# A change to a kernel

A Trainium2 kernel in Tile. Each change is traced through the code before it is run; then its result is given, and at the end why.

## The inputs

From the reference program:

~~~python
kernel_name = 'mk_sandwich_d1_jaxref_r4_72d827'
_drawn_inputs = setup_inputs
def setup_inputs(seed: int=0):
    np.random.seed(seed)
    _w = jnp.asarray
    def _L0_attn_setup():
        import jax, jax.numpy as jnp
        import numpy as np
        D_MODEL = 256
        NUM_HEADS = 16
        D_H = D_MODEL // NUM_HEADS
        BATCH, SEQ = (4, 512)
        key = jax.random.key(seed)
        kx, kq, kk, kv, ko = jax.random.split(key, 5)
        sigma = (2.0 / (D_MODEL + D_MODEL)) ** 0.5
        def trunc(k):
            return jax.random.truncated_normal(k, -3.0, 3.0, (D_MODEL, D_MODEL), dtype=jnp.float32) * sigma
        return {'x': jax.random.normal(kx, (BATCH, SEQ, D_MODEL), dtype=jnp.float32), 'Wq': trunc(kq), 'Wk': trunc(kk), 'Wv': trunc(kv), 'Wo': trunc(ko)}
    _L0_attn_in = _L0_attn_setup()
    def _L0_ffn_setup():
        import jax, jax.numpy as jnp
        import numpy as np
        ALPHA = 1.702
        LIMIT = 7.0
        TOP_K = 2
        key = jax.random.key(seed)
        ks = jax.random.split(key, 4)
        B, S, H, E, I = (2, 256, 256, 8, 512)
        return {'hidden_states': jax.random.normal(ks[0], (B, S, H), jnp.float32), 'router_weight': jax.random.normal(ks[1], (E, H), jnp.float32), 'router_bias': jnp.zeros((E,), jnp.float32), 'gate_up_proj': jax.random.normal(ks[2], (E, H, 2 * I), jnp.float32) * 0.02, 'gate_up_bias': jnp.zeros((E, 2 * I), jnp.float32), 'down_proj': jax.random.normal(ks[3], (E, I, H), jnp.float32) * 0.02, 'down_bias': jnp.zeros((E, H), jnp.float32)}
    _L0_ffn_in = _L0_ffn_setup()
    _d = {'L0_attn_x': _L0_attn_in['x'], 'L0_attn_Wq': _L0_attn_in['Wq'], 'L0_attn_Wk': _L0_attn_in['Wk'], 'L0_attn_Wv': _L0_attn_in['Wv'], 'L0_attn_Wo': _L0_attn_in['Wo'], 'L0_ffn_router_weight': _L0_ffn_in['router_weight'], 'L0_ffn_router_bias': _L0_ffn_in['router_bias'], 'L0_ffn_gate_up_proj': _L0_ffn_in['gate_up_proj'], 'L0_ffn_gate_up_bias': _L0_ffn_in['gate_up_bias'], 'L0_ffn_down_proj': _L0_ffn_in['down_proj'], 'L0_ffn_down_bias': _L0_ffn_in['down_bias']}
    _x0 = _d['L0_attn_x']
    _d['L0_attn_x'] = jax.random.normal(jax.random.fold_in(jax.random.key(seed), 1), (8, 1024, 256), dtype=_x0.dtype)
    del _x0
    return _d
def setup_inputs(seed=0):
    import zlib
    import numpy as np
    out = dict(_drawn_inputs(seed))
    spreads = {'L0_ffn_router_bias': (0.0, 0.486),
     'L0_ffn_gate_up_bias': (0.0, 0.1),
     'L0_ffn_down_bias': (0.0, 0.1)}
    factors = {}
    for name, (base, spread) in spreads.items():
        noise = np.random.default_rng([zlib.crc32(name.encode()), seed]).standard_normal(out[name].shape)
        drawn = base * np.exp(spread * noise) if base else spread * noise
        out[name] = jnp.asarray(drawn.astype(out[name].dtype))
    for name, factor in factors.items():
        out[name] = (out[name] * factor).astype(out[name].dtype)
    return out
~~~

## The kernel

This version passes the check below. Parts that the changes do not touch are left out, as marked.

~~~python
import itertools
from collections import deque
from contextlib import ExitStack
import concourse.bass as bass
import concourse.tile as tile
from concourse import mybir
from concourse.bass import ds, ts
from concourse.masks import make_identity
from concourse._compat import with_exitstack
F32 = mybir.dt.float32
AF = mybir.ActivationFunctionType
ALU = mybir.AluOpType
AX = mybir.AxisListType
PSUM = bass.MemoryType.PSUM
P = 128
EPS = 1e-5
NEG = -3.0e38
ALPHA = 1.702
LIMIT = 7.0
def piece(pe=0.0, dve=0.0, act=0.0, pool=0.0, after=0):
    return (pe, dve, act, pool), after
class Job:
    def __init__(self, gen, now):
        self.gen = gen
        self._next(now)
    def _next(self, now):
        got = next(self.gen, None)
        self.done = got is None
        if not self.done:
            self.cost, after = got
            self.ready = now + after
    def run(self, now):
        self._next(now)
def lockstep(*gens):
    live = list(gens)
    while live:
        for g in list(live):
            if next(g, "end") == "end":
                live.remove(g)
# ... lines 40 to 55 left out
):
    nc = tc.nc
    B, S, D = x.shape
    H = 16
    DH = D // H
    HS = 32
    HG = P // HS
    NG = H // HG
    VS = DH + 1
    KT = D // P
    NB = S // P
    QC = 512
    NC = S // QC
    E = router_w.shape[0]
    FF = down.shape[1]
    FT = FF // P
    TB = 512
    NT = B * S // TB
    NTB = TB // P
    I32 = mybir.dt.int32
    TOPK = 2
    TS = 256
    TN = TS // P
    R = B * S + TS
    ROWS = E * R + TS
    FULL = B * S * TOPK // TS
    HALVES = E
    NTILES = FULL + HALVES
    SURE = HALVES - 3
    EARLY = 16
    BETWEEN = [FULL - 8, FULL - 6]
    FREE = NT - 3
    SOON = NT - 1
    EACH = TB * TOPK // TS
    due_at = [min(max(EACH * (n + 1) + 5, EARLY), FULL - 1) for n in range(SOON)]
    const = ctx.enter_context(tc.tile_pool(name="const", bufs=1))
    small = ctx.enter_context(tc.tile_pool(name="small", bufs=4))
    dram = ctx.enter_context(tc.tile_pool(name="dram", bufs=1, space=bass.MemoryType.DRAM))
    x1_dram = [
        dram.tile([P, NTB, D], F32, tag=f"x1d{t}", name=f"x1d{t}") for t in range(NT)
    ]
    XD = D + 2
    xs_dram = dram.tile([ROWS, XD], F32, name="xsd")
    NOWHERE = B * S * TOPK + NTILES * (TS + 1)
    yt_dram = dram.tile([NOWHERE + TB * TOPK, D], F32, name="ytd")
    bias_dram = dram.tile([E, P, 2 * FT + D], F32, name="biasd")
    x_t = x.rearrange("b (t n p) d -> (b t) p n d", p=P, n=NTB)
    out_t = out.rearrange("b (t n p) d -> (b t) p n d", p=P, n=NTB)
    ident = const.tile([P, P], F32, name="ident")
    make_identity(nc, ident)
    nhalf_seg = const.tile([P, NTB + 1], F32, name="nhalf_seg")
    nhalf, seg_e = nhalf_seg[:, :NTB], nhalf_seg[:, NTB:]
    nc.gpsimd.memset(nhalf, -0.5)
    cmask = const.tile([P, QC], F32, name="cmask")
# ... lines 110 to 114 left out
    lower = const.tile([P, NTB, E, E], F32, name="lower")
# ... lines 116 to 120 left out
    upper = const.tile([P, NTB, E, E], F32, name="upper")
# ... lines 122 to 126 left out
    before = const.tile([P, P], F32, name="before")
# ... lines 128 to 132 left out
    ones = const.tile([P, P], F32, name="ones")
    nc.gpsimd.memset(ones, 1.0)
    region = const.tile([P, NTB, E], F32, name="region")
# ... lines 136 to 139 left out
    zeros = const.tile([P, TN, XD], F32, name="zeros")
# ... lines 141 to 145 left out
    place = const.tile([P, NTB], F32, name="place")
# ... lines 147 to 150 left out
    wT = {
        name: const.tile([P, KT, D], F32, name=f"w{name}T") for name in ("q", "k", "v", "o")
    }
    rw32 = const.tile([P, KT, HS], F32, name="rw32")
    nc.gpsimd.memset(rw32, 0.0)
    rbias = const.tile([P, NTB, E], F32, name="rbias")
    slots = const.tile([P, NT, TOPK, NTB], I32, name="slots")
    chosen_w = const.tile([P, NT, TOPK, NTB], F32, name="chosen_w")
    counts = const.tile([P, NT + 1, E], F32, name="counts")
    nc.gpsimd.memset(counts, 0.0)
    routed = []
    mixed = const.tile([P, NT + 2], I32, name="mixed")
# ... lines 163 to 166 left out
    itile = const.tile([P, NTILES], F32, name="itile")
    def count_up(ramp):
        nc.gpsimd.iota(
            ramp, pattern=[[1, NTILES]], base=0, channel_multiplier=0,
            allow_small_or_imprecise_dtypes=True,
        )
# ... lines 173 to 178 left out
    xp = ctx.enter_context(tc.tile_pool(name="xload", bufs=3))
    XS = TN * XD
    IN_X = NB * D // (TN * D)
    def x_buffer(name):
        return xp.tile([P, IN_X * XS], F32, tag="x", name=name)
    def load_x(b):
        xt = x_buffer(f"x_{b}")[:, : NB * D].rearrange("p (n d) -> p n d", n=NB)
        for t in range(NB // NTB):
            nc.sync.dma_start(out=xt[:, ts(t, NTB), :], in_=x_t[b * (NB // NTB) + t])
        return xt
    xs = {0: load_x(0)}
    fixed, loose = [], []
    free = [True]
    def in_order(put, scatter=False):
        if free[0]:
            return
        for before_it in fixed if scatter else fixed + loose:
            tc.add_manual_dep(
                put.ins, before_it,
                mybir.DependencyInfo(mybir.DependencyClass.NoSync, mybir.DependencyReason.DATA),
                reason="order of the source",
            )
        if scatter:
            loose.append(put.ins.name)
        else:
            fixed[:], loose[:] = [put.ins.name], []
    def apart(put, group):
        tc.declare_no_dep(put.ins, group=group, reason="scatters to different rows")
        tc.add_to_no_dep_group(group, put.ins)
    def ahead_of(load, group):
        tc.add_to_no_dep_group(group, load.ins)
    def loaded(ap, most, engine=mybir.EngineType.SP):
        return nc.values_load(
            ap, engines=[engine], min_val=0, max_val=most,
            skip_runtime_bounds_check_because="tables made on the chip from counts of tokens",
        )
    def slot_rows(at, n=TN):
        return xs_dram[ds(at, n * P), :].rearrange("(n p) d -> p n d", p=P)
    def blocks(i):
        return TN if i < FULL else 1
    def fill_tails():
        tail = small.tile([P, E], F32, tag="tail", name="tail")
        nc.vector.tensor_tensor(tail, counts[:, NT, :], region[:, 0, :], ALU.add)
        itail = small.tile([P, E], I32, tag="itail", name="itail")
        nc.vector.tensor_copy(itail, tail)
        for e in range(E):
            at = loaded(itail[0:1, e : e + 1], E * R)
            apart(nc.sync.dma_start(out=slot_rows(at), in_=zeros), "xs")
    LATE = 4
    tables = {
        n: const.tile([1, 2, NTILES], I32, name=f"table{n}") for n in (NT - LATE, NT)
    }
    regions = {
        n: const.tile([P, NTILES], F32, name=f"regions{n}") for n in (NT - LATE, NT)
    }
    known = set()
    taken = const.tile([P, E], F32, name="taken")
    of_e = const.tile([P, E], F32, name="of_e")
    nc.vector.tensor_scalar(of_e, region[:, 0, :], 1.0 / R, seg_e, ALU.mult, ALU.is_equal)
    def table(nr):
        yield piece(dve=0.8)
        first_ones = nr < NT
        log = TS.bit_length() - 1
        ni = tp.tile([P, NT + 1, E], I32, tag="ni", name=f"ni_{nr}")
        fi = tp.tile([P, E], I32, tag="fi", name=f"fi_{nr}")
# ... lines 244 to 248 left out
        else:
            spare = tp.tile([P, KT, QC], F32, tag="aT0", name=f"spare_{nr}")
# ... lines 251 to 265 left out
        yield piece(dve=0.6)
        nf = tp.tile([P, NT + 1, E], F32, tag="nf", name=f"nf_{nr}")
        nc.vector.tensor_copy(nf, ni)
        yield piece(dve=0.7)
# ... lines 270 to 286 left out
        new = tp.tile([P, NT, E], F32, tag="new", name=f"new_{nr}")
        nc.vector.tensor_tensor(new, nf[:, 1:, :], nf[:, :NT, :], ALU.subtract)
        if first_ones:
            nc.vector.memset(new[:, nr:, :], 0.0)
        yield piece(pe=0.6, dve=0.2, after=3 if first_ones else 5)
        ps = bank(P, 3)
# ... lines 293 to 299 left out
        seg = tp.tile([P, 3], F32, tag="seg", name=f"seg_{nr}")
        nc.vector.tensor_copy(seg, ps)
        yield piece(pe=0.3, dve=0.9, after=2)
        ps = bank(P, 3)
        nc.tensor.matmul(ps[:, 0:2], lhsT=before, rhs=seg[:, 0:2], start=True, stop=True)
        if not first_ones:
            nc.tensor.matmul(ps[:, 2:3], lhsT=ones, rhs=seg[:, 0:1], start=True, stop=True)
        ends = tp.tile([P, 2], F32, tag="ends", name=f"ends_{nr}")
# ... lines 308 to 320 left out
        at = tp.tile([P, 1], F32, tag="at", name=f"at_{nr}")
# ... lines 322 to 326 left out
        yield piece(dve=1.0)
        mine = tp.tile([P, NTILES], F32, tag="mine", name=f"mine_{nr}")
# ... lines 329 to 332 left out
        two = tp.tile([P, 2, NTILES], F32, tag="two", name=f"two_{nr}")
# ... lines 334 to 346 left out
        yield piece(pe=0.5, dve=0.6, after=2 if first_ones else 5)
        ps = bank(P, 2, NTILES)
        nc.tensor.matmul(
            ps.rearrange("o k i -> o (k i)"), lhsT=ones,
            rhs=two.rearrange("p k i -> p (k i)"), start=True, stop=True,
# ... lines 352 to 357 left out
        if first_ones:
            yield piece(dve=0.9)
            some = tp.tile([P, 1], F32, tag="some", name=f"some_{nr}")
# ... lines 361 to 364 left out
            each = tp.tile([P, E], F32, tag="each", name=f"each_{nr}")
            nc.vector.tensor_scalar(each, of_e, some, None, ALU.mult)
            yield piece(pe=0.3, dve=0.2, after=1)
            ps = bank(P, E)
            nc.tensor.matmul(ps, lhsT=ones, rhs=each, start=True, stop=True)
            nc.vector.tensor_copy(taken, ps)
        known.add(nr)
# ... lines 372 to 430 left out
    def ln_steps(src, nb):
        st = small.tile([P, NTB, 6], F32, tag="st", name="st")
        mv = small.tile([P, NTB, 2], F32, tag="mv", name="mv")
# ... lines 434 to 437 left out
        yield piece(dve=0.2)
        ve = small.tile([P, NTB], F32, tag="ve", name="ve")
# ... lines 440 to 442 left out
        yield piece(pool=1.1, after=1)
        rstd = small.tile([P, NTB], F32, tag="rstd", name="rstd")
        in_order(nc.gpsimd.tensor_tensor(rstd[:, :nb], ve[:, :nb], nhalf[:, :nb], ALU.pow))
        return mv, rstd
    def ln_stats(src, nb):
        steps = ln_steps(src, nb)
        while True:
            try:
                next(steps)
            except StopIteration as end:
                return end.value
    def ln_apply(dst, src, mv, rstd, n, engine=None):
        put = (engine or nc.vector).tensor_scalar(
            dst, src, mv[:, n, 0:1], rstd[:, n : n + 1], ALU.subtract, ALU.mult
        )
        if engine is nc.gpsimd:
            in_order(put)
    tp = ctx.enter_context(tc.tile_pool(name="tables", bufs=1))
    ap2 = ctx.enter_context(tc.tile_pool(name="attn2", bufs=2))
    ps_b = ctx.enter_context(tc.tile_pool(name="ps_b", bufs=1, space=PSUM))
    banks = deque(ps_b.tile([P, 2 * D], F32, name=f"bank{i}") for i in range(3))
    def bank(parts, *free):
        at = banks[0]
        banks.rotate(-1)
        size = 1
        for n in free:
            size *= n
        at = at[:parts, :size]
        if len(free) == 2:
            return at.rearrange("p (a b) -> p a b", b=free[1])
        if len(free) == 3:
            return at.rearrange("p (a b c) -> p a b c", b=free[1], c=free[2])
        return at
    with ExitStack() as attn:
        ap0 = attn.enter_context(tc.tile_pool(name="attn0", bufs=1))
        ap1 = attn.enter_context(tc.tile_pool(name="attn1", bufs=1))
        ap3 = attn.enter_context(tc.tile_pool(name="attn3", bufs=2))
        ptp = attn.enter_context(tc.tile_pool(name="pt", bufs=3))
        ps_a = attn.enter_context(tc.tile_pool(name="ps_a", bufs=2, space=PSUM))
        ps_v = attn.enter_context(tc.tile_pool(name="ps_v", bufs=1, space=PSUM))
        NU = 3
        vps, qPs, kPs = [], [], []
        uns, xnTs = {}, {}
        for i in range(2):
            vps.append(ap1.tile([P, NB, H * VS + HS - VS], F32, name=f"vpad{i}"))
        for i in range(NU):
            qPs.append(ap1.tile([P, S], F32, name=f"qP{i}"))
            kPs.append(ap1.tile([P, S], F32, name=f"kP{i}"))
        mxs = [ap1.tile([P, HG, NB, 3], F32, name=f"mx{i}") for i in range(2)]
        nm = ap1.tile([P, HS], F32, name="nm")
        def fill(i):
            in_order(nc.gpsimd.memset(qPs[i], 0.0))
            in_order(nc.gpsimd.memset(kPs[i], 1.0))
        def turn_x(b, t, xn, kt):
            ps = bank(P, NTB, P)
            for n in range(NTB):
                nc.tensor.transpose(ps[:, n, :], xn[:, n, ts(kt, P)], ident)
            nc.scalar.copy(xnTs[b][:, kt, ts(t, TB)], ps.rearrange("p n c -> p (n c)"))
        def weights(name, wr, kt):
            ps = bank(P, KT, P)
            for ot in range(KT):
                nc.tensor.transpose(ps[:, ot, :], wr[:, ot, ts(kt, P)], ident)
            nc.scalar.activation(
                wT[name][:, kt, :], ps.rearrange("p t o -> p (t o)"), AF.Copy,
                scale=DH**-0.5 if name == "q" else 1.0,
            )
        def begin():
# ... lines 510 to 513 left out
            ):
                wr[name] = ap2.tile([P, KT, D], F32, tag=tag, name=f"wr_{name}")
                queue.dma_start(out=wr[name], in_=w.rearrange("(t p) i -> p t i", p=P))
            wr["r"] = ap2.tile([E, D], F32, tag="xT", name="rwr")
            nc.scalar.dma_start(out=wr["r"], in_=router_w)
            wr["gub"] = ap2.tile([E * 2 * FT, P], F32, tag="xT", name="gubr")
# ... lines 520 to 525 left out
            xnTs[0] = ap0.tile([P, KT, S], F32, tag="xnT", name="xnT_0")
            steps = [ln_steps(xt[:, ts(t, NTB), :], NTB) for t in range(NC)]
            def all_of(gen):
                while True:
                    try:
                        next(gen)
                    except StopIteration as end:
                        return end.value
            def apply(t, mv, rstd):
                shift = small.tile([P, NTB], F32, tag="shift", name="shift")
# ... lines 536 to 539 left out
                xn = ap3.tile([P, NTB, D], F32, tag="xn", name=f"xn_0_{t}")
# ... lines 541 to 550 left out
            for name in ("q", "k"):
                uns[0, 0, name] = ap0.tile(
# ... lines 553 to 582 left out
        def others(wr):
# ... lines 584 to 596 left out
            ps = bank(P, KT, E)
            for kt in range(KT):
                nc.tensor.transpose(ps[:, kt, :], rwr[:, ts(kt, P)], ident[:E, :E])
            nc.vector.tensor_copy(rw32[:, :, :E], ps)
            yield piece(pe=0.2, dve=0.4)
            ps = bank(P, E * 2 * FT)
            nc.tensor.transpose(ps, gubr, ident[: E * 2 * FT, : E * 2 * FT])
            bias = ap2.tile([P, E, 2 * FT], F32, tag="lgT", name="bias")
            nc.vector.tensor_copy(bias, ps.rearrange("p (e c) -> p e c", e=E))
# ... lines 606 to 613 left out
        def prep(b):
            xt = xs[b]
            xnT = ap0.tile([P, KT, S], F32, tag="xnT", name=f"xnT_{b}")
            xnTs[b] = xnT
            for t in range(NB // NTB):
                mv, rstd = yield from ln_steps(xt[:, ts(t, NTB), :], NTB)
                xn = ap3.tile([P, NTB, D], F32, tag="xn", name=f"xn_{b}_{t}")
# ... lines 621 to 626 left out
        def values(b):
            xnT = xnTs[b]
            for n2 in range(NB // 2):
                yield piece(pe=1.75, act=0.6, after=0 if n2 else 1)
                ps = bank(P, 2, D)
                for k in range(2):
# ... lines 633 to 643 left out
        def project_chunk(b, g2, name, c):
            ps = bank(P, QC)
            for kt in range(KT):
                nc.tensor.matmul(
                    ps, lhsT=wT[name][:, kt, ts(g2, P)], rhs=xnTs[b][:, kt, ts(c, QC)],
                    start=(kt == 0), stop=(kt == KT - 1),
                )
            nc.scalar.copy(uns[b, g2, name][:, ts(c, QC)], ps)
        def project(b, g2):
            for name in ("q", "k"):
                uns[b, g2, name] = ap0.tile(
                    [P, S], F32, tag=f"un{name}{g2}", name=f"un{name}_{b}_{g2}"
                )
                for c in range(NC):
                    yield piece(pe=1.75, act=0.6, after=0 if c else 1)
                    project_chunk(b, g2, name, c)
        def spread(u, cols=slice(0, S)):
            b, g = divmod(u, NG)
            row = qPs[u % NU].rearrange("(h r) (a n s) -> h r a n s", r=HS, n=TN, s=D)
            for a in range(S // (TN * D) if u >= NU else 0):
                nc.sync.dma_start(out=row[:, DH, a], in_=zeros[:HG, :, :D])
            for name, dsts in (("q", qPs), ("k", kPs)):
                for hh in range(HG):
                    nc.sync.dma_start(
                        out=dsts[u % NU][ds(hh * HS, DH), cols],
                        in_=uns[b, g // 2, name][ds((g % 2 * HG + hh) * DH, DH), cols],
                    )
        n = QC // P
        assert n == 4 and NC == 2
        WHOLE, EDGE, TWO = range(3)
        STEPS = []
# ... lines 675 to 685 left out
        K = len(STEPS)
        def maxima_tiles(u):
# ... lines 688 to 691 left out
            def rows(c):
# ... lines 693 to 697 left out
                nmT = ap2.tile([HS, P], F32, tag="nmT", name=f"nmT_{u}_{c}")
# ... lines 699 to 712 left out
            def of_two(k):
                (i, _, w), (i2, _, _) = STEPS[k][1]
                return slice(i, i2 + 1, i2 - i), w == P
            def pair_of_heads(k, pair):
                kind, tiles, _ = STEPS[k]
                ps = ps_a.tile([P, 2, QC], F32, tag="a", name=f"sa_{u}_{k}_{pair}")
                def scores(hh, part):
                    if part == len(tiles):
                        return
                    i, c, w = tiles[part]
                    at = sum(t[2] for t in tiles[:part])
                    r = ds((2 * pair + hh) * HS, HS)
                    nc.tensor.matmul(
                        ps[:, hh, ds(at, w)], lhsT=qP[r, ts(i, P)], rhs=kP[r, ds(c * QC, w)],
                        start=True, stop=True,
                    )
                def reduce():
# ... lines 730 to 740 left out
                    else:
                        both, short = of_two(k)
                        if k not in edges:
                            edges[k] = ap2.tile(
# ... lines 745 to 760 left out
            def counted_off(k):
                for c in {i // n for i, _, _ in STEPS[k][1]}:
                    left[c] -= 1
                    if not left[c]:
                        rows_of[u, c] = start(urgent, rows(c))
            def masked_edges(k):
                d = edges.pop(k)
                yield piece(pool=1.25)
                in_order(nc.gpsimd.affine_select(
                    out=d, in_=d, compare_op=ALU.is_ge, fill=NEG,
                    base=0, pattern=[[0, HG], [0, 2], [-1, P]], channel_multiplier=1,
                ))
                yield piece(dve=1.2, after=1)
                nc.vector.tensor_reduce(mx[:, :, of_two(k)[0], 1], d, AX.X, ALU.max)
                counted_off(k)
            def done(k):
                if k in edges:
                    start(urgent, masked_edges(k))
                else:
                    counted_off(k)
            return pair_of_heads, done
        def values_tiles(u):
            b, g = divmod(u, NG)
            qP, kP, vp = qPs[u % NU], kPs[u % NU], vps[b % 2]
            state, avs_of, begun = {}, {}, set()
            def parts(k):
                at = 0
                for c, j, off in STEPS[k][2]:
                    yield c, j, off, at
                    at += QC - off
            def pair_of_heads(k, pair):
                if k not in state:
                    state[k] = ptp.tile([P, HG, QC], F32, tag="pT", name=f"pT_{u}_{k}")
                pT = state[k]
                if u == B * NG - 1 and pair:
                    both = ps_a.tile([P, 2, QC], F32, tag="a", name=f"sb_{u}_{k}_{pair}")
                    into = [both[:, hh, :] for hh in range(2)]
                else:
                    into = [bank(P, QC) for hh in range(2)]
                half = QC // 2
                def pieces(hh, part):
                    c, j, off, at = list(parts(k))[part]
                    if hh and len(STEPS[k][2]) == 1:
                        return [(c, j, off, at, half), (c, j, off + half, at + half, half)]
                    return [(c, j, off, at, QC - off)]
                def scores(hh, part):
                    if part == len(STEPS[k][2]):
                        return
                    r = ds((2 * pair + hh) * HS, HS)
                    for c, j, off, at, w in pieces(hh, part):
                        nc.tensor.matmul(
                            into[hh][:, ds(at, w)], lhsT=kP[r, ts(j, P)],
                            rhs=qP[r, ds(c * QC + off, w)],
                            start=True, stop=True,
                        )
                def exps():
                    if u == B * NG - 1 and pair:
                        nc.scalar.activation(pT[:, ts(pair, 2), :], both, AF.Exp)
                        return
                    for at in range(2):
                        nc.scalar.activation(
                            pT[:, 2 * pair, ts(at, half)], into[0][:, ts(at, half)], AF.Exp
                        )
                    nc.scalar.activation(pT[:, 2 * pair + 1, :], into[1], AF.Exp)
                return scores, exps
            def masked(k):
                if STEPS[k][0] == WHOLE:
                    return
                for c, j, off, at in parts(k):
                    d = state[k][:, :, ds(at, P)]
                    in_order(nc.gpsimd.affine_select(
                        out=d, in_=d, compare_op=ALU.is_ge, fill=0.0,
                        base=0, pattern=[[0, HG], [1, P]], channel_multiplier=-1,
                    ))
            def weighted(k, half):
                pT = state[k]
                lo, hi = half * QC // 2, (half + 1) * QC // 2
                for c, j, off, at in parts(k):
# ... lines 839 to 841 left out
                    if c not in begun:
                        avs_of[c] = ps_v.tile([P, QC], F32, tag="v", name=f"av_{u}_{c}")
# ... lines 844 to 855 left out
                    if last:
                        avs = ap2.tile([P, QC], F32, tag="avs", name=f"avs_{u}_{c}")
# ... lines 858 to 864 left out
        def normalize(u, c, avs):
            b, g = divmod(u, NG)
            if (b, c) not in aTs:
                pool, tag = (ap2, "aT") if b % 2 else (tp, f"aT{c}")
                aTs[b, c] = pool.tile([P, KT, QC], F32, tag=tag, name=f"aT_{b}_{c}")
            yield piece(dve=0.6)
            ph = avs.rearrange("p (s r) -> p s r", r=HS)
            rec = ap2.tile([P, QC // HS], F32, tag="rec", name=f"rec_{u}_{c}")
# ... lines 873 to 878 left out
            avn = ap2.tile([P, QC], F32, tag="avs", name=f"avn_{u}_{c}")
# ... lines 880 to 888 left out
        def finish(b, c):
# ... lines 890 to 895 left out
            y = ap2.tile([P, NTB, D], F32, tag="y", name=f"y_{b}_{c}")
            for n2 in range(NTB // 2):
                yield piece(pe=1.75, act=0.6, after=0 if n2 else 2)
                ps = bank(P, 2, D)
                for k in range(2):
# ... lines 901 to 926 left out
        def normed(dst, src):
            mv, rstd = yield from ln_steps(src, NTB)
            yield piece(dve=0.2, after=2)
            shift = small.tile([P, NTB], F32, tag="shift", name="shift")
# ... lines 931 to 941 left out
        def route(t, x1, last):
            xn = ap2.tile([P, NTB, XD], F32, tag="xn2", name=f"xn2_{t}")
# ... lines 944 to 952 left out
            xT = ap2.tile([P, KT, TB], F32, tag="xT", name=f"xT_{t}")
            for kt in range(KT):
                yield piece(pe=0.5, act=0.6, after=0 if kt else 2)
                ps = bank(P, NTB, P)
                for n in range(NTB):
                    nc.tensor.transpose(ps[:, n, :], xn[:, n, ts(kt, P)], ident)
                nc.scalar.copy(xT[:, kt, :], ps.rearrange("p n c -> p (n c)"))
            yield piece(pe=0.6, act=0.3, after=1 + 2 * more)
            ps = bank(P, P)
# ... lines 962 to 967 left out
            lgT = ap2.tile([P, P], F32, tag="lgT", name=f"lgT_{t}")
            nc.scalar.copy(lgT, ps)
            yield piece(pe=0.2, dve=0.2, after=1 + more)
            lps = bank(P, NTB, HS)
            nc.tensor.transpose(lps.rearrange("p n r -> p (n r)"), lgT, ident)
            lg = ap2.tile([P, NTB, E], F32, tag="lg", name=f"lg_{t}")
            nc.vector.tensor_tensor(lg, lps[:, :, :E], rbias, ALU.add)
            yield piece(dve=0.4)
            mx = small.tile([P, NTB], F32, tag="lmx", name="lmx")
# ... lines 977 to 981 left out
            sc = ap2.tile([P, NTB, E], F32, tag="sc", name=f"sc_{t}")
# ... lines 983 to 986 left out
            sm = small.tile([P, NTB], F32, tag="lsm", name="lsm")
# ... lines 988 to 993 left out
            rank = ap2.tile([P, NTB, E], F32, tag="rank", name=f"rank_{t}")
            s_j = sc.unsqueeze(2).to_broadcast([P, NTB, E, E])
            s_e = sc.unsqueeze(3).to_broadcast([P, NTB, E, E])
            gt = ap2.tile([P, NTB, E, E], F32, tag="gt", name=f"gt_{t}")
            ge = ap2.tile([P, NTB, E, E], F32, tag="ge", name=f"ge_{t}")
# ... lines 999 to 1007 left out
            is_r = ap2.tile([P, TOPK, NTB, E], F32, tag="is_r", name=f"is_r_{t}")
            chosen = ap2.tile([P, NTB, E], F32, tag="chosen", name=f"chosen_{t}")
# ... lines 1010 to 1013 left out
            cps = bank(P, 2, NTB, E)
            for k, m in enumerate((before, ones)):
                nc.tensor.matmul(
                    cps[:, k].rearrange("p n e -> p (n e)"), lhsT=m,
                    rhs=chosen.rearrange("p n e -> p (n e)"), start=True, stop=True,
                )
            counted = ap2.tile([P, 2, NTB, E], F32, tag="counted", name=f"counted_{t}")
            nc.vector.tensor_copy(counted, cps)
            yield piece(dve=1.5)
            slot = ap2.tile([P, NTB, E], F32, tag="slot", name=f"slot_{t}")
# ... lines 1024 to 1027 left out
            for n in range(NTB):
                nc.vector.tensor_tensor(slot[:, n, :], slot[:, n, :], so_far, ALU.add)
                after = counts[:, nth + 1, :]
                if n + 1 < NTB:
                    after = small.tile([P, E], F32, tag="after", name="after")
                nc.vector.tensor_tensor(after, so_far, counted[:, 1, n, :], ALU.add)
                so_far = after
            for of, dst in ((slot, slots), (sc, chosen_w)):
                yield piece(dve=0.6)
                pick = ap2.tile([P, TOPK, NTB, E], F32, tag="pick", name=f"pick_{t}")
# ... lines 1038 to 1040 left out
                if dst is slots:
                    sf = ap2.tile([P, TOPK, NTB], F32, tag="sf", name=f"sf_{t}")
# ... lines 1043 to 1050 left out
            first_of = ap2.tile([P, NTB, E], F32, tag="rank", name=f"first_{t}")
            nc.vector.tensor_tensor(first_of, is_r[:, 0], region, ALU.mult)
            nc.vector.tensor_reduce(xn[:, :, D + 1], first_of, AX.X, ALU.add)
            for r in range(TOPK):
                for n in range(NTB):
                    yield piece(pool=1.1, after=0 if n or r else 1)
                    put = nc.gpsimd.indirect_dma_start(
                        out=xs_dram[:, :],
                        out_offset=bass.IndirectOffsetOnAxis(ap=slots[:, t, r, n : n + 1], axis=0),
# ... lines 1060 to 1072 left out
        def start(kind, gen):
            job = Job(gen, now)
            kind.append(job)
            return job
        def emit(kind, job):
            job.run(now)
            if job.done:
                kind.remove(job)
        def candidates():
            for kind in (urgent, due[:1], back):
                for job in list(kind):
                    yield (due if kind is not urgent and kind is not back else kind), job
        def earn(*us):
            for i, more in enumerate(us):
                credit[i] = min(credit[i] + more, 1.3 if i == 3 else 0.9)
        def affordable(least, most):
            for kind, job in candidates():
                if job.ready <= now and least <= job.cost[0] <= most and all(
                    not cost or has >= 0 or (kind is urgent and not i)
                    for i, (cost, has) in enumerate(zip(job.cost, credit))
                ):
                    return kind, job
        def spend(least=0.0, most=9.0):
            found = affordable(least, most)
            if found:
                kind, job = found
                found = job.cost
                for i, cost in enumerate(job.cost):
                    credit[i] -= cost
                emit(kind, job)
            return found
        def pump(*us, most=9.0):
            nonlocal now
            earn(*us)
            while True:
                got = spend(most=most)
                if not got:
                    break
                if got[0] >= 0.3 and most <= 1.0:
                    most = min(most, 0.29)
            now += 1
        def finish_by(*jobs):
            while not all(job.done for job in jobs):
                emit(due, due[0])
        def finish_all():
            while urgent or due or back:
                for kind, job in candidates():
                    emit(kind, job)
        early = {}
        def load_early():
            flat = x_buffer("early")
            for i in range(IN_X):
                early[i] = flat[:, ts(i, XS)].rearrange("p (n d) -> p n d", n=TN)
                at = loaded(tables[NT - LATE][:, 1, i : i + 1], E * R)
                ahead_of(nc.sync.dma_start(out=early[i], in_=slot_rows(at)), "xs")
        DELAY = 2
# ... lines 1129 to 1227 left out
    def pool(name, bufs, **where):
        return ctx.enter_context(
            tc.tile_pool(name=name, bufs=bufs, reuse_waits="tile", **where)
        )
# ... lines 1232 to 1237 left out
    def load_tile(i):
# ... lines 1239 to 1241 left out
        if xs_sb is None:
            at = loaded(tab[:, 1, i : i + 1], E * R)
            xs_sb = m4.tile([P, TN, XD], F32, tag="xs", name=f"xs_{i}")
# ... lines 1245 to 1248 left out
        wg = m3.tile([P, KT, 2 * FF], F32, tag="wg", name=f"wg_{i}")
# ... lines 1250 to 1252 left out
        bs = m4.tile([P, 2 * FT + D], F32, tag="bs", name=f"bs_{i}")
# ... lines 1254 to 1256 left out
        wd = m4.tile([P, FT, D], F32, tag="wd", name=f"wd_{i}")
# ... lines 1258 to 1261 left out
    places = m1.tile([P, NTILES, TN], I32, name="places")
    def turned(i, xs_sb):
        ps = ps_x.tile([P, KT, TS], F32, tag="x", name=f"xtps_{i}")
        nb = blocks(i)
        for kt in range(KT):
            for n in range(nb):
                nc.tensor.transpose(ps[:, kt, ts(n, P)], xs_sb[:, n, ts(kt, P)], ident)
        xT = m2.tile([P, KT, TS], F32, tag="xsT", name=f"xsT_{i}")[:, :, : nb * P]
        nc.scalar.copy(xT, ps[:, :, : nb * P])
        far = m4.tile([P, TN], F32, tag="far", name=f"far_{i}")[:, :nb]
        xs_sb = xs_sb[:, :nb, :]
        nc.vector.tensor_scalar(
            far, xs_sb[:, :, D], float(B * S * TOPK), float(i * (TS + 1)), ALU.is_ge, ALU.mult
        )
        nc.vector.scalar_tensor_tensor(
            far, xs_sb[:, :, D + 1], regions[NT - LATE if i < EARLY else NT][:, i : i + 1], far,
            ALU.not_equal, ALU.add,
        )
        nc.vector.tensor_tensor(places[:, i, :nb], far, xs_sb[:, :, D], ALU.add)
        return xT
    def quarter(i, f, xT, wg, bs, act):
        w = blocks(i) * P
        ps = ps_gu.tile([P, 2, TS], F32, tag="gu", name=f"gu_{i}_{f}")
        for half in range(2):
# ... lines 1286 to 1294 left out
        gt = m3.tile([P, TS], F32, tag="gate", name=f"gate_{i}_{f}")[:, :w]
        nc.vector.tensor_scalar(gt, ps[:, 0, :w], bs[:, f : f + 1], LIMIT, ALU.add, ALU.min)
        sg = m3.tile([P, TS], F32, tag="sig", name=f"sig_{i}_{f}")[:, :w]
        nc.scalar.activation(sg, gt, AF.Sigmoid, scale=ALPHA)
        up = m3.tile([P, TS], F32, tag="up", name=f"up_{i}_{f}")[:, :w]
# ... lines 1300 to 1305 left out
        def product():
            nc.vector.scalar_tensor_tensor(
                act[:, f, :w], up, 1.0 - LIMIT, sg, ALU.max, ALU.mult
            )
        return product
    def lower_half(i, act, wd, bs, final=False):
        nb = blocks(i)
        y = m4.tile([P, TN, D], F32, tag="ys", name=f"ys_{i}")
        if final:
            pss = [
                ps_gu.tile([P, 1, D], F32, tag="gu", name=f"dn_{i}_{n}") for n in range(TN)
            ]
        else:
            ps = bank(P, TN, D)
            pss = [ps[:, n : n + 1, :] for n in range(TN)]
        for n in range(nb):
            for f in range(FT):
# ... lines 1323 to 1329 left out
        if not final:
            nc.vector.tensor_tensor(
                y[:, :nb], ps[:, :nb],
                bs[:, 2 * FT :].unsqueeze(1).to_broadcast([P, nb, D]), ALU.add,
            )
        for n in range(nb):
            put = nc.gpsimd.indirect_dma_start(
                out=yt_dram[:, :],
                out_offset=bass.IndirectOffsetOnAxis(ap=places[:, i, n : n + 1], axis=0),
# ... lines 1339 to 1344 left out
    def both(r, final=False, own=None):
        t = routed[r]
        def like(pool, tag, name):
            return (own or pool).tile([P, NTB, D], F32, tag=tag, name=f"{name}_{t}")
        x1 = like(ap2, "y", "x1")
        nc.sync.dma_start(out=x1, in_=x1_dram[t])
        if own:
            yy = own.tile([P, NTB * TOPK * D], F32, tag="yy", name=f"yy_{t}")
# ... lines 1353 to 1355 left out
        def results(at):
            return yt_dram[ds(at, TB * TOPK), :].rearrange(
                "(p n r) d -> p n r d", p=P, n=NTB
            )
        of = results(t * TB * TOPK)
# ... lines 1361 to 1364 left out
            def load(rows):
                ahead_of(nc.sync.dma_start(out=yy, in_=rows), "yt")
# ... lines 1367 to 1374 left out
        st = small.tile([P, NTB, 6], F32, tag="st", name="st")
        mv = small.tile([P, NTB, 2], F32, tag="mv", name="mv")
        ve = small.tile([P, NTB], F32, tag="ve", name="ve")
        rstd = small.tile([P, NTB], F32, tag="rstd", name="rstd")
        shift = small.tile([P, NTB], F32, tag="shift", name="shift")
        size = NTB // 2 if final else NTB
# ... lines 1381 to 1421 left out
    def tile_alone(i):
        xs_sb, wg, bs, wd = load_tile(i)
        xT = turned(i, xs_sb)
        act = m2.tile([P, FT, TS], F32, tag="act", name=f"act_{i}")
        last = None
# ... lines 1427 to 1432 left out
        for _ in lower_half(i, act, wd, bs):
            pass
    AHEAD = 2
    engines = mybir.EngineType
    with tc.manual_schedule(engines={engines.PE, engines.DVE, engines.Activation}):
        free[0] = False
        loads = {0: load_tile(0)}
        for i in range(IN_X, 2 * IN_X):
            at = loaded(tables[NT - LATE][:, 1, i : i + 1], E * R)
            early[i] = m4.tile([P, TN, XD], F32, tag="xs", name=f"xs_{i}")
# ... lines 1443 to 1446 left out
        behind, left = None, None
        waiting = deque()
        ready = 0
        ends = deque()
        def an_end(i):
            if ends and i >= ends[0][0]:
                stepped.add(ends[0][1])
                if next(ends[0][1], "end") == "end":
                    ends.popleft()
        stepped = set()
        order = []
# ... lines 1458 to 1463 left out
        for nth, i in enumerate(order):
# ... lines 1465 to 1471 left out
            act = m2.tile([P, FT, TS], F32, tag="act", name=f"act_{i}")
            for f in range(FT):
# ... lines 1474 to 1487 left out
                if f == 2:
                    if nth + 1 < len(order):
                        then = order[nth + 1]
                        xTs[then] = turned(then, loads[then][0])
                    if behind:
                        for _ in behind:
                            pass
# ... lines 1495 to 1498 left out
            ):
                waiting.append(ready)
                ready += 1
            if waiting and len(ends) < 2:
                work = both(waiting.popleft())
                next(work)
                wait = 2 if full < FULL - 3 else 1.5 if full < FULL - 1 else 1.625
# ... lines 1506 to 1508 left out
        for _ in behind:
# ... lines 1510 to 1530 left out
        free[0] = True
_INS = [
# ... lines 1533 to 1536 left out
_OUTS = [((8, 1024, 256), "float32")]
def kernel(**inputs):
# ... lines 1539 to 1545 left out
    for name in _INS:
        a = _np.ascontiguousarray(inputs[name])
        arrays[f"in_{name}_dram"] = a
        args.append(
            nc.dram_tensor(
# ... lines 1551 to 1553 left out
    for i, (shape, dtype) in enumerate(_OUTS):
        dt = _mybir.dt.from_np(_np.dtype(dtype))
        args.append(nc.dram_tensor(f"out_{i}_dram", shape, dt, kind="ExternalOutput").ap())
# ... lines 1557 to 1559 left out
    got = tuple(r.results[0][f"out_{i}_dram"] for i in range(len(_OUTS)))
    return got[0]
~~~

## The check

Each version is built for the chip and then run in the instruction-level simulator with its race detector on. The run must end, and the outputs must be finite and agree with the reference within bounds. A version can fail by a data race, a semaphore race, a deadlock, NaN or inf, wrong values, a read of memory that it has not written, or a refusal by the build. The simulator fills memory that was never written with NaN and refuses most reads of bytes that still belong to an earlier tile. Tile gives a tile its slot at its first write; tiles of one tag take their slots in the order in which the code first writes them, while other ready work may be reordered; a deadlock over slots is found when the kernel is built. The race detector takes semaphore waits and drains, with what follows from them, as order. Queue order serves between TensorE's matmuls and transposes, except in the row-tile case below; on another engine it does not order a compute instruction's write after an earlier compute instruction's read, whatever the distance. It also counts as data races, when nothing orders them, two engines on one PSUM bank and 32-partition quadrant, reads included; two matmuls from different row tiles of one tiling mode into one bank and quadrant; and two Pool instructions in which different Q7 cores both read or both write the same 16 partitions, the cores being counted from each operand's start partition. A wait on an engine's compute instruction covers its earlier compute instructions. Most reads of SBUF or PSUM bytes last written under another tensor's name are refused, padding included.

## Change 1, to the kernel above

~~~diff
--- before.py
+++ after.py
@@ -289,7 +289,7 @@
         if first_ones:
             nc.vector.memset(new[:, nr:, :], 0.0)
         yield piece(pe=0.6, dve=0.2, after=3 if first_ones else 5)
-        ps = bank(P, 3)
+        ps = ps_b.tile([P, 3], F32, tag="b", name=f"segps_{nr}")
         if first_ones:
             odd = new
         for k, v in enumerate((new, odd, nf[:, :NT, :])):
@@ -300,7 +300,7 @@
         seg = tp.tile([P, 3], F32, tag="seg", name=f"seg_{nr}")
         nc.vector.tensor_copy(seg, ps)
         yield piece(pe=0.3, dve=0.9, after=2)
-        ps = bank(P, 3)
+        ps = ps_b.tile([P, 3], F32, tag="b", name=f"firstps_{nr}")
         nc.tensor.matmul(ps[:, 0:2], lhsT=before, rhs=seg[:, 0:2], start=True, stop=True)
         if not first_ones:
             nc.tensor.matmul(ps[:, 2:3], lhsT=ones, rhs=seg[:, 0:1], start=True, stop=True)
@@ -345,7 +345,7 @@
             )
         nc.vector.tensor_scalar(two[:, 0, :], mine, seg_e, None, ALU.mult)
         yield piece(pe=0.5, dve=0.6, after=2 if first_ones else 5)
-        ps = bank(P, 2, NTILES)
+        ps = ps_b.tile([P, 2, NTILES], F32, tag="b", name=f"tabps_{nr}")
         nc.tensor.matmul(
             ps.rearrange("o k i -> o (k i)"), lhsT=ones,
             rhs=two.rearrange("p k i -> p (k i)"), start=True, stop=True,
@@ -365,7 +365,7 @@
             each = tp.tile([P, E], F32, tag="each", name=f"each_{nr}")
             nc.vector.tensor_scalar(each, of_e, some, None, ALU.mult)
             yield piece(pe=0.3, dve=0.2, after=1)
-            ps = bank(P, E)
+            ps = ps_b.tile([P, E], F32, tag="b", name=f"takenps_{nr}")
             nc.tensor.matmul(ps, lhsT=ones, rhs=each, start=True, stop=True)
             nc.vector.tensor_copy(taken, ps)
         known.add(nr)
@@ -459,20 +459,7 @@
             in_order(put)
     tp = ctx.enter_context(tc.tile_pool(name="tables", bufs=1))
     ap2 = ctx.enter_context(tc.tile_pool(name="attn2", bufs=2))
-    ps_b = ctx.enter_context(tc.tile_pool(name="ps_b", bufs=1, space=PSUM))
-    banks = deque(ps_b.tile([P, 2 * D], F32, name=f"bank{i}") for i in range(3))
-    def bank(parts, *free):
-        at = banks[0]
-        banks.rotate(-1)
-        size = 1
-        for n in free:
-            size *= n
-        at = at[:parts, :size]
-        if len(free) == 2:
-            return at.rearrange("p (a b) -> p a b", b=free[1])
-        if len(free) == 3:
-            return at.rearrange("p (a b c) -> p a b c", b=free[1], c=free[2])
-        return at
+    ps_b = ctx.enter_context(tc.tile_pool(name="ps_b", bufs=3, space=PSUM))
     with ExitStack() as attn:
         ap0 = attn.enter_context(tc.tile_pool(name="attn0", bufs=1))
         ap1 = attn.enter_context(tc.tile_pool(name="attn1", bufs=1))
@@ -494,12 +481,12 @@
             in_order(nc.gpsimd.memset(qPs[i], 0.0))
             in_order(nc.gpsimd.memset(kPs[i], 1.0))
         def turn_x(b, t, xn, kt):
-            ps = bank(P, NTB, P)
+            ps = ps_b.tile([P, NTB, P], F32, tag="b", name=f"xps_{b}_{t}_{kt}")
             for n in range(NTB):
                 nc.tensor.transpose(ps[:, n, :], xn[:, n, ts(kt, P)], ident)
             nc.scalar.copy(xnTs[b][:, kt, ts(t, TB)], ps.rearrange("p n c -> p (n c)"))
         def weights(name, wr, kt):
-            ps = bank(P, KT, P)
+            ps = ps_b.tile([P, KT, P], F32, tag="b", name=f"wps_{name}_{kt}")
             for ot in range(KT):
                 nc.tensor.transpose(ps[:, ot, :], wr[:, ot, ts(kt, P)], ident)
             nc.scalar.activation(
@@ -594,12 +581,12 @@
                     yield piece(pe=0.3, act=0.45)
                     weights(name, wr[name], kt)
             yield piece(pe=0.3, dve=0.2)
-            ps = bank(P, KT, E)
+            ps = ps_b.tile([P, KT, E], F32, tag="b", name="rps")
             for kt in range(KT):
                 nc.tensor.transpose(ps[:, kt, :], rwr[:, ts(kt, P)], ident[:E, :E])
             nc.vector.tensor_copy(rw32[:, :, :E], ps)
             yield piece(pe=0.2, dve=0.4)
-            ps = bank(P, E * 2 * FT)
+            ps = ps_b.tile([P, E * 2 * FT], F32, tag="b", name="gubps")
             nc.tensor.transpose(ps, gubr, ident[: E * 2 * FT, : E * 2 * FT])
             bias = ap2.tile([P, E, 2 * FT], F32, tag="lgT", name="bias")
             nc.vector.tensor_copy(bias, ps.rearrange("p (e c) -> p e c", e=E))
@@ -628,7 +615,7 @@
             xnT = xnTs[b]
             for n2 in range(NB // 2):
                 yield piece(pe=1.75, act=0.6, after=0 if n2 else 1)
-                ps = bank(P, 2, D)
+                ps = ps_b.tile([P, 2, D], F32, tag="b", name=f"vps_{b}_{n2}")
                 for k in range(2):
                     for kt in range(KT):
                         nc.tensor.matmul(
@@ -642,7 +629,7 @@
                     ps.rearrange("p n (h d) -> p n h d", d=DH),
                 )
         def project_chunk(b, g2, name, c):
-            ps = bank(P, QC)
+            ps = ps_b.tile([P, QC], F32, tag="b", name=f"pj{name}_{b}_{g2}_{c}")
             for kt in range(KT):
                 nc.tensor.matmul(
                     ps, lhsT=wT[name][:, kt, ts(g2, P)], rhs=xnTs[b][:, kt, ts(c, QC)],
@@ -794,34 +781,28 @@
                 pT = state[k]
                 if u == B * NG - 1 and pair:
                     both = ps_a.tile([P, 2, QC], F32, tag="a", name=f"sb_{u}_{k}_{pair}")
-                    into = [both[:, hh, :] for hh in range(2)]
+                    banks = [both[:, hh, :] for hh in range(2)]
                 else:
-                    into = [bank(P, QC) for hh in range(2)]
-                half = QC // 2
-                def pieces(hh, part):
-                    c, j, off, at = list(parts(k))[part]
-                    if hh and len(STEPS[k][2]) == 1:
-                        return [(c, j, off, at, half), (c, j, off + half, at + half, half)]
-                    return [(c, j, off, at, QC - off)]
+                    banks = [
+                        ps_b.tile([P, QC], F32, tag="b", name=f"sb_{u}_{k}_{2 * pair + hh}")
+                        for hh in range(2)
+                    ]
                 def scores(hh, part):
                     if part == len(STEPS[k][2]):
                         return
+                    c, j, off, at = list(parts(k))[part]
                     r = ds((2 * pair + hh) * HS, HS)
-                    for c, j, off, at, w in pieces(hh, part):
-                        nc.tensor.matmul(
-                            into[hh][:, ds(at, w)], lhsT=kP[r, ts(j, P)],
-                            rhs=qP[r, ds(c * QC + off, w)],
-                            start=True, stop=True,
-                        )
+                    nc.tensor.matmul(
+                        banks[hh][:, ds(at, QC - off)], lhsT=kP[r, ts(j, P)],
+                        rhs=qP[r, ds(c * QC + off, QC - off)],
+                        start=True, stop=True,
+                    )
                 def exps():
                     if u == B * NG - 1 and pair:
                         nc.scalar.activation(pT[:, ts(pair, 2), :], both, AF.Exp)
                         return
-                    for at in range(2):
-                        nc.scalar.activation(
-                            pT[:, 2 * pair, ts(at, half)], into[0][:, ts(at, half)], AF.Exp
-                        )
-                    nc.scalar.activation(pT[:, 2 * pair + 1, :], into[1], AF.Exp)
+                    for hh in range(2):
+                        nc.scalar.activation(pT[:, 2 * pair + hh, :], banks[hh], AF.Exp)
                 return scores, exps
             def masked(k):
                 if STEPS[k][0] == WHOLE:
@@ -896,7 +877,7 @@
             y = ap2.tile([P, NTB, D], F32, tag="y", name=f"y_{b}_{c}")
             for n2 in range(NTB // 2):
                 yield piece(pe=1.75, act=0.6, after=0 if n2 else 2)
-                ps = bank(P, 2, D)
+                ps = ps_b.tile([P, 2, D], F32, tag="b", name=f"yps_{b}_{c}_{n2}")
                 for k in range(2):
                     for kt in range(KT):
                         nc.tensor.matmul(
@@ -953,12 +934,12 @@
             xT = ap2.tile([P, KT, TB], F32, tag="xT", name=f"xT_{t}")
             for kt in range(KT):
                 yield piece(pe=0.5, act=0.6, after=0 if kt else 2)
-                ps = bank(P, NTB, P)
+                ps = ps_b.tile([P, NTB, P], F32, tag="b", name=f"x2ps_{t}_{kt}")
                 for n in range(NTB):
                     nc.tensor.transpose(ps[:, n, :], xn[:, n, ts(kt, P)], ident)
                 nc.scalar.copy(xT[:, kt, :], ps.rearrange("p n c -> p (n c)"))
             yield piece(pe=0.6, act=0.3, after=1 + 2 * more)
-            ps = bank(P, P)
+            ps = ps_b.tile([P, P], F32, tag="b", name=f"lpsT_{t}")
             for kt in range(KT):
                 for n in range(NTB):
                     nc.tensor.matmul(
@@ -968,7 +949,7 @@
             lgT = ap2.tile([P, P], F32, tag="lgT", name=f"lgT_{t}")
             nc.scalar.copy(lgT, ps)
             yield piece(pe=0.2, dve=0.2, after=1 + more)
-            lps = bank(P, NTB, HS)
+            lps = ps_b.tile([P, NTB, HS], F32, tag="b", name=f"lps_{t}")
             nc.tensor.transpose(lps.rearrange("p n r -> p (n r)"), lgT, ident)
             lg = ap2.tile([P, NTB, E], F32, tag="lg", name=f"lg_{t}")
             nc.vector.tensor_tensor(lg, lps[:, :, :E], rbias, ALU.add)
@@ -1011,7 +992,7 @@
                 nc.vector.tensor_scalar(is_r[:, r], rank, float(r), None, ALU.is_equal)
             nc.vector.tensor_scalar(chosen, rank, float(TOPK), None, ALU.is_lt)
             yield piece(pe=0.6, dve=0.2, after=1 + 4 * more)
-            cps = bank(P, 2, NTB, E)
+            cps = ps_b.tile([P, 2, NTB, E], F32, tag="b", name=f"cps_{t}")
             for k, m in enumerate((before, ones)):
                 nc.tensor.matmul(
                     cps[:, k].rearrange("p n e -> p (n e)"), lhsT=m,
@@ -1053,7 +1034,7 @@
             nc.vector.tensor_reduce(xn[:, :, D + 1], first_of, AX.X, ALU.add)
             for r in range(TOPK):
                 for n in range(NTB):
-                    yield piece(pool=1.1, after=0 if n or r else 1)
+                    yield piece(pool=1.1, after=0 if last and (n or r) else 1)
                     put = nc.gpsimd.indirect_dma_start(
                         out=xs_dram[:, :],
                         out_offset=bass.IndirectOffsetOnAxis(ap=slots[:, t, r, n : n + 1], axis=0),
@@ -1316,7 +1297,7 @@
                 ps_gu.tile([P, 1, D], F32, tag="gu", name=f"dn_{i}_{n}") for n in range(TN)
             ]
         else:
-            ps = bank(P, TN, D)
+            ps = ps_b.tile([P, TN, D], F32, tag="b", name=f"dn_{i}")
             pss = [ps[:, n : n + 1, :] for n in range(TN)]
         for n in range(nb):
             for f in range(FT):
@@ -1332,6 +1313,7 @@
                 y[:, :nb], ps[:, :nb],
                 bs[:, 2 * FT :].unsqueeze(1).to_broadcast([P, nb, D]), ALU.add,
             )
+        yield
         for n in range(nb):
             put = nc.gpsimd.indirect_dma_start(
                 out=yt_dram[:, :],
@@ -1489,9 +1471,13 @@
                     if nth + 1 < len(order):
                         then = order[nth + 1]
                         xTs[then] = turned(then, loads[then][0])
+                    if behind and blocks(order[nth - 1]) == TN:
+                        next(behind)
                     if behind:
-                        for _ in behind:
-                            pass
+                        next(behind)
+                if f == FT - 1 and behind:
+                    for _ in behind:
+                        pass
                 if i + AHEAD < EARLY:
                     pump(1.2, 1.4, 1.0, 0.7)
             while ready < SOON and full >= due_at[ready] and (
~~~

### Trace

1. The diff, hunk by hunk.
 - `table` (four hunks): `bank(...)` becomes fresh `ps_b` tiles `segps`, `firstps`, `tabps` and `takenps`, tag "b".
 - Pool: `ps_b` goes from bufs=1 with three named tiles to bufs=3. `bank` and the deque are removed.
 - `turn_x`, `weights`, `others` (two), `values`, `project_chunk`, `finish`, `route` (four) and `lower_half` get the same replacement.
 - `values_tiles.pair_of_heads`: two fresh tiles; the half-width matmuls and half-width exps become whole ones.
 - `route`: `after` of the scatter pieces becomes 1 unless `last`.
 - `lower_half`: a `yield` is added before the scatters.
 - Main loop: at f == 2 `behind` gets one or two `next` calls, and it is exhausted at f == FT - 1.

2. Space and names. The widest "b" tile is [P, 512] F32, 2048 bytes, which is one bank. Three slots make 3 banks. `ps_a` has [P, 2, 512], 2 banks times bufs=2, so 4; `ps_v` has 1. The total is 8, as before, and it fits exactly. Every printed caller of `bank` appears in the diff: 4 in `table`, 1 each in `turn_x` and `weights`, 2 in `others`, then `values`, `project_chunk`, `values_tiles`, `finish`, 4 in `route`, and `lower_half`. No printed call is left without a definition. The local `banks` in `pair_of_heads` collides with nothing that remains.

3. Does any reader touch bytes that its fresh tile did not write? With persistent banks, an unwritten column would have been stale under the same name; now it would belong to another tile and be refused.
 - `exps` reads `banks[hh]`, all 512 columns. `scores` writes `ds(at, QC - off)` for each part, with `at += QC - off`. Causal widths in a chunk are 512, 384, 256 and 128; pairs such as 384 + 128 or 256 + 256 give 512. The list `STEPS` is left out. A printed line nevertheless settles it: at `u == B * NG - 1` with `pair` 1, the passing version used a fresh `ps_a` tile for each k and read it whole in one Exp. For those steps each head's columns are therefore all written, and `STEPS` does not depend on u.
 - `rps` [P, 2, 8]: two transposes fill both kt, and the copy reads all of it.
 - `gubps` [P, 64]: one transpose, E*2*FT = 8*2*4 = 64 columns.
 - `lps`: a transpose of [128, 128] fills it; the add reads `[:, :, :E]`.
 - `cps`: k = 0 and 1 both written, 32 columns each.
 - `dn_i`: with nb = 1 only `ps[:, :1]` is read by the add.
 - `takenps`, `tabps`: one matmul covers each tile.
 - `segps`: the k loop runs over three values for three columns; its body is left out.
 - `firstps`: with `first_ones` column 2 is not written. `ends` is [P, 2], but its reads are left out; the printed lines give column 2 a writer only for `not first_ones`.
 - `lpsT`: the matmul lines are left out; `rw32` is 32 columns padded with zeros and the n loop has 4 trips, which makes 4*32 = 128 rows.
 No printed read goes outside its writes.

4. Row tiles. The heads of a pair start at partitions `(2*pair+hh)*32`, so hh = 0 and 1 are different row tiles. Their outputs are two simultaneously live tiles, hence two banks. The parts of one hh share `r`, hence one row tile. When a slot passes to a later tile, its first matmul waits for the release, which depends on all accessors of the old tile, the Exp included. The Exp in turn waited for the matmuls. The bank conflict is closed.

5. Slots: can a fourth tile wait for a first one whose reader comes later? In the old rotation the fourth `bank()` returned the first bank. Had its writes been issued before the first user's reads, those reads would have got the wrong contents in source order. Outside the main loop the emission structure is unchanged apart from the scatter pacing, whose pieces use no PSUM. Most pieces allocate, write and read with no `yield` between them. `pair_of_heads` holds two tiles until `exps`, with a third slot left.

6. The main loop holds `dn_i` differently. FT = 512/128 = 4, so f == 2 and f == FT - 1 = 3 are neighbouring trips. If the unseen loop yields once per n, then for nb = 2 the first two `next` calls leave the matmuls done and the add not yet issued; the add follows with a later step. Between the steps at f == 2 and f == 3 lies at least one `pump`, while i + 2 < 16. Its pieces take "b" tiles. Does PE then wait for a slot that only the later add frees? `dn_i` holds one slot; the pumped pieces each write and read at once, so the other two slots recycle among them. Slots come from a free pool rather than a fixed rotation, so the held slot is not needed. At i = 14 and later no pump intervenes. Quarters use `ps_gu`, a different tag. No cycle follows from the printed lines.

7. Could `next(behind)` run off the end? The body lines with the inner yields (1323 to 1329) and the lines 1474 to 1487 are left out. The new code asks for one extra step when `blocks(...) == TN`, matching a per-n yield: nb = 2 gives at least two plus the added one, nb = 1 gives at least one plus the added one. In both counts one yield or more remains for the loop at f = 3. This agrees, but cannot be proved from what is printed.

8. Scatter to `yt_dram`. It moves from f = 2 to f = 3 of the following tile. `both` is started only in the `while ready < SOON` block after the f loop, so the scatter of the previous tile is still issued before any `both` started in that trip. `y` and `places` remain live: `y` is in `m4`, and `places` is one const-like tile with its own column i. `an_end` positions inside the f loop are not seen, but `due_at` carries a margin of 5 tiles.

9. Route pacing. With `after=1` each of the 8 scatters of a non-last block waits a pump tick. A load of `xs_dram` must be issued after the scatters it needs, because its dependency reaches only earlier source instructions. `candidates` serves `due[:1]`, one at a time, and `finish_by` and `finish_all` force emission regardless of `ready`. Delay alone thus does not reorder the due queue. Where `table` and `load_early` are started is left out, so the last link is unseen.

10. Engine legality: the matmul of up to 512 columns stays in one bank, and ScalarE reads PSUM. The removed half-width instructions carried no separate wait beyond their data dependency and the same-bank order.

11. Weighing: the riskiest new access is `nc.scalar.activation(pT[:, 2 * pair + hh, :], banks[hh], AF.Exp)`, a whole read of a fresh tile. It is closed by `at += QC - off` together with the whole read of `both` that already passed. Remaining doubts are the count of `next` steps and the pacing, neither of which shows a fault in printed lines. The forecast is that the version passes.

Verdict before the run: it passes the check (chance of passing: 79 in 100).

### Result

The version passed the check. It also gave the right result on a Trainium2 chip.

## Why change 1 passed

A near version failed with a data race:

~~~text
PsumBankConflict: PSUM bank conflict (core 0): PE WRITE(bank2_154) and the earlier Activation READ(bank2_154) both use PSUM bank 2, partitions 0-31, and nothing orders them: the earlier instruction is Activation instruction #46 and engine PE is only synchronized with Activation instructions through #45.
Prior Instruction I-541 : ACT Activation out=[dt.float32@pT_0_0_534_set+1280:[[2048, 128], [1, 256]]] in=[dt.float32@bank2_154_set+256:[[512, 128], [1, 256]], 0, 1, 0] func=ActivationFunctionType.Exp  update:S[Activation_49]++1
[cut]
~~~

From that version to this one (the hunks that bear on the fault; 16 others are left out):

~~~diff
--- before.py
+++ after.py
@@ -460,19 +460,5 @@
     tp = ctx.enter_context(tc.tile_pool(name="tables", bufs=1))
     ap2 = ctx.enter_context(tc.tile_pool(name="attn2", bufs=2))
-    ps_b = ctx.enter_context(tc.tile_pool(name="ps_b", bufs=1, space=PSUM))
-    banks = deque((i, ps_b.tile([P, 2 * D], F32, name=f"bank{i}")) for i in range(3))
-    upper_read = {}
-    def bank(parts, *free):
-        i, at = banks[0]
-        banks.rotate(-1)
-        size = 1
-        for n in free:
-            size *= n
-        at = at[:parts, :size]
-        if len(free) == 2:
-            at = at.rearrange("p (a b) -> p a b", b=free[1])
-        if len(free) == 3:
-            at = at.rearrange("p (a b c) -> p a b c", b=free[1], c=free[2])
-        return at, upper_read.pop(i, None), i
+    ps_b = ctx.enter_context(tc.tile_pool(name="ps_b", bufs=3, space=PSUM))
     with ExitStack() as attn:
         ap0 = attn.enter_context(tc.tile_pool(name="attn0", bufs=1))
@@ -796,39 +782,26 @@
                 if u == B * NG - 1 and pair:
                     both = ps_a.tile([P, 2, QC], F32, tag="a", name=f"sb_{u}_{k}_{pair}")
-                    into = [(both[:, hh, :], None, None) for hh in range(2)]
+                    banks = [both[:, hh, :] for hh in range(2)]
                 else:
-                    into = [bank(P, QC) for hh in range(2)]
-                half = QC // 2
-                def pieces(hh, part):
-                    c, j, off, at = list(parts(k))[part]
-                    if hh and len(STEPS[k][2]) == 1:
-                        return [(c, j, off, at, half), (c, j, off + half, at + half, half)]
-                    return [(c, j, off, at, QC - off)]
+                    banks = [
+                        ps_b.tile([P, QC], F32, tag="b", name=f"sb_{u}_{k}_{2 * pair + hh}")
+                        for hh in range(2)
+                    ]
                 def scores(hh, part):
                     if part == len(STEPS[k][2]):
                         return
+                    c, j, off, at = list(parts(k))[part]
                     r = ds((2 * pair + hh) * HS, HS)
-                    dst, reads, _ = into[hh]
-                    for c, j, off, at, w in pieces(hh, part):
-                        put = nc.tensor.matmul(
-                            dst[:, ds(at, w)], lhsT=kP[r, ts(j, P)],
-                            rhs=qP[r, ds(c * QC + off, w)],
-                            start=True, stop=True,
-                        )
-                        if reads is not None and at + w <= half:
-                            tc.declare_no_dep(
-                                put.ins, reads, reason="reads the other half of the bank"
-                            )
+                    nc.tensor.matmul(
+                        banks[hh][:, ds(at, QC - off)], lhsT=kP[r, ts(j, P)],
+                        rhs=qP[r, ds(c * QC + off, QC - off)],
+                        start=True, stop=True,
+                    )
                 def exps():
                     if u == B * NG - 1 and pair:
                         nc.scalar.activation(pT[:, ts(pair, 2), :], both, AF.Exp)
                         return
-                    dst, _, i = into[0]
-                    for at in range(2):
-                        got = nc.scalar.activation(
-                            pT[:, 2 * pair, ts(at, half)], dst[:, ts(at, half)], AF.Exp
-                        )
-                    upper_read[i] = got.ins
-                    nc.scalar.activation(pT[:, 2 * pair + 1, :], into[1][0], AF.Exp)
+                    for hh in range(2):
+                        nc.scalar.activation(pT[:, 2 * pair + hh, :], banks[hh], AF.Exp)
                 return scores, exps
             def masked(k):
~~~

The place most easily broken is the reuse of a `ps_b` bank while ScalarE still reads it. Each score tile of `values_tiles`, except those of the last unit's second pair in `ps_a`, is now a fresh `ps_b.tile([P, QC], F32, tag="b", ...)` of one whole bank, three slots in all. Tile's release of a slot depends on every accessor, so the first matmul into a reused slot waits for the Exp over `banks[hh]`. No printed line exempts a PSUM access.

The near version exempted one. `bank` handed back `upper_read.pop(i, None)`, the Exp of the upper half, and `scores` called `tc.declare_no_dep(put.ins, reads, reason="reads the other half of the bank")` where `at + w <= half`. The message shows that read: `bank2_154_set+256`, 256 columns, into `pT_0_0` at 1280 = 2*512 + 256, head 2's upper half. PE was synchronized only through Activation #45, and the read is #46. The PE writer's id is cut; likely it is such an exempted lower-half matmul.

The deciding rule is in the check's statement, the message and the Trainium skill's PSUM page: two engines on one bank and 32-partition quadrant collide, disjoint columns included. The kernel before the change had the half-width Exps too, but no `declare_no_dep` on them, so Tile kept the same-bank order.

The trace in hindsight. The forecast was right. Step 4 decided it: the first matmul into a reused slot waits for the release, which covers the Exp.

Step 8 is false in "`due_at` carries a margin of 5 tiles". With EACH = 4, FULL = 64 and SOON = 15, n = 14 gives min(65, 63) = 63, which is 3 past 60; n = 0 gives 16, which is 12 past 4. Step 8 also misplaces the start of `both`: the printed call stands in the `if waiting and len(ends) < 2:` block after that `while`. Its "only" is not supported either, since `waiting` receives at most SOON = 15 of the NT = 16 blocks and the call passes neither `final` nor `own`, while lines 1510 to 1530 are left out. The printed call does still follow the f loop.

Steps 3, 6, 7 and 9 leaned partly on left-out lines: the `ends` reads, the inner yields of `lower_half`, and the starts of `table` and `load_early`. The pass settles that the `next` calls do not run out, that the held `dn_i` slot makes no cycle, and, in the simulator, that the scatter pacing is harmless.

To carry over. When PSUM scratch changes between hand-rotated banks and pool tiles, check that each matmul into a reused bank still waits for the last ScalarE or VectorE read of that bank and quadrant. Disjoint columns do not justify a `declare_no_dep` there.
